# A change to a kernel

A Trainium2 kernel in raw Bass. Each change is traced through the code before it is run; then its result is given, and at the end why.

## The kernel

This version passes the check below. Parts that the changes do not touch are left out, as marked.

~~~python
from contextlib import ExitStack
import concourse.bass as bass
from concourse import mybir
P = 128
F32 = mybir.dt.float32
BF16 = mybir.dt.bfloat16
U32 = mybir.dt.uint32
I32 = mybir.dt.int32
ALU = mybir.AluOpType
ACT = mybir.ActivationFunctionType
X_AXIS = mybir.AxisListType.X
S = 512
TT = S // P
E = 128
H = 16
D = E // H
G = 4
HG = H // G
VW = 32
PARTS = 3
MAXROW = 96
HALF = P // 2
SLAB = PARTS * D
MAX_ROWS = (MAXROW, 32)
STACK_DMAS = 14
# ... lines 26 to 31 left out
QUADS = G * TT
UNITS = QUADS * HG
PSLOTS = 2 * HG
class Mem:
    def __init__(self, nc, ctx):
        self.nc, self.ctx = nc, ctx
    def sb(self, name, shape, dt=F32):
        return self.ctx.enter_context(self.nc.sbuf_tensor(name, shape, dt))
    def sem(self, name):
        return self.ctx.enter_context(self.nc.semaphore(name))
def stack_parts(sp, stacks, scratch, g, stacked, wanted=(0, 1)):
    for which in wanted:
        stack = stacks[which]
        for half in range(2):
            slots = g * HG + 2 * half
            base = which * PARTS * P * S + slots * S
            def copy(row, part, step, blocks):
                sp.dma_start(stack[row:row + blocks * D, slots:slots + 2, :].rearrange("p h t -> p (h t)"),
                             bass.AP(scratch.tensor, base + part * P * S, [[step * P * S, blocks], [H * S, D], [1, 2 * S]])
                             ).then_inc(stacked, 16)
            for i in range(PARTS):
                blocks = PARTS if half == 0 or i < PARTS - 1 else PARTS - 1
                if which == 0:
                    copy(HALF * half + SLAB * i, i, 0, blocks)
                else:
                    copy(HALF * half + SLAB * i, 0, 1, blocks)
            if half:
                copy(0, PARTS - 1, 0, 1)
def stack_part(eng, stack, scratch, g, which, n, stacked):
    half, i = divmod(n, PARTS) if n < 2 * PARTS else (1, PARTS)
    slots = g * HG + 2 * half
    blocks = 1 if i == PARTS else PARTS if half == 0 or i < PARTS - 1 else PARTS - 1
    row = 0 if i == PARTS else HALF * half + SLAB * i
    part = PARTS - 1 if i == PARTS else i if which == 0 else 0
    step = 0 if which == 0 else 1
    eng.dma_start(stack[row:row + blocks * D, slots:slots + 2, :].rearrange("p h t -> p (h t)"),
                  bass.AP(scratch.tensor, (which * PARTS + part) * P * S + slots * S, [[step * P * S, blocks], [H * S, D], [1, 2 * S]])
                  ).then_inc(stacked, 16)
def stack_max(sp, stack, rowmaxT, g, max_rows):
    for half in range(2):
        slots = g * HG + 2 * half
        for i in range(PARTS):
            row, src = MAX_ROWS[half] + i, (2 * i + half) * 2 * TT
            sp.dma_start(stack[row:row + 1, slots:slots + 2, :].rearrange("p h (t q) -> p (h t) q", q=P),
                         rowmaxT[src:src + 2 * TT, :]).then_inc(max_rows, 16)
# ... lines 77 to 85 left out
class Quantiser:
    def __init__(self, nc, tmp, step, rows, nblocks):
        self.nc, self.step, self.rows, self.nblocks = nc, step, rows, nblocks
# ... lines 89 to 95 left out
    def largest(self, src, part=0, parts=1):
# ... lines 97 to 123 left out
    def scales(self, eng, base, scaled):
        eng.wait_ge(self.step, (base + 1))
        eng.tensor_scalar(self.scale, self.amax, -1.0 / 6.0, -1e-12, ALU.mult, ALU.min).then_inc(scaled, 1)
# ... lines 127 to 136 left out
ST = STEP * TT
TILE = 128
# ... lines 139 to 144 stand in the diff
S_PAIRS = 2
T_BANKS_1 = 3
AHEAD = 10
class Uses:
    def __init__(self, NB, middle, end, ring_of, first, last, ahead, only, pairs):
        self.NB, self.ahead, self.only = NB, ahead, only
# ... lines 151 to 173 left out
    def due(self, table, s):
        found = []
        for kind, k, offset, *batches in table:
            b, rest = divmod(s - offset, QUADS)
# ... lines 178 to 183 left out
def expert_tiles(NB):
    most = 2 * NB * S // TILE + NE - 1
    return -(-most // PAIR) * PAIR
def spare_tiles(NB):
    return expert_tiles(NB) - 2 * NB * S // TILE
def layer_zero(nc, m, psum, dram, NB):
    wqk, wv, x = m["wqk0"], m["wv0"], m["x"]
    ident, ident_bf = m["ident"], m["ident_bf"]
    s_banks, t_banks, pv_bank = psum[0:S_BANKS], psum[S_BANKS:S_BANKS + T_BANKS], psum[7]
    scratch = dram["scratch"]
    LN = 7
    F = 12
    region, TC = routed_rows(NB), -(-expert_tiles(NB) // P)
    WIDTH = {b: 2 if b < NB - 2 else 1 for b in range(NB) if b % 2 or b >= NB - 2}
# ... lines 198 to 203 left out
    END = [("v", 0, -3), ("qk", 0, -14), ("qk", 1, -13), ("proj", 0, F + 21), ("gate", 0, F + 31), ("rank", 0, F + 36),
           ("count", 0, F + 39)]
    ACT_WORK = [("normalise2", 0, F + 26), ("normalise2", 1, F + 27), ("ratio", 0, F + 34)]
# ... lines 207 to 210 left out
    POOL_WORK = [("split_max", g, 4 * g + 4) for g in range(G)]
# ... lines 212 to 216 left out
    SP_WORK = [("max_out", g, 4 * g + 7) for g in range(G)] + [("parts", 0, -11), ("parts", 1, -9)]
# ... lines 218 to 220 left out
    ONLY = {kind: set(WIDTH) for kind in ("gate", "rank", "ratio", "best", "which", "chosen", "find", "before", "shares", "scatter")}
# ... lines 222 to 227 left out
    FIRST, LAST = -30, QUADS * (NB - 1) + F + 40
# ... lines 229 to 233 left out
    with ExitStack() as ctx:
        mem = Mem(nc, ctx)
        sb = lambda name, shape, dt=F32: mem.sb("l0_" + name, shape, dt)
        sem = lambda name: mem.sem("l0_" + name)
        q_stack, k_stack, v_aug = m["q_stack"], m["k_stack"], m["v_aug"]
# ... lines 239 to 243 left out
        rowmax = sb("rowmax", [P, 2, HG * TT])
        rowmax_parts = sb("rowmax_parts", [P, PARTS, HG * TT], BF16)
        rowmax_rest = sb("rowmax_rest", [P, HG * TT])
        rowmaxT = sb("rowmaxT", [PARTS * HG * TT, P], BF16)
# ... lines 248 to 257 left out
        in_step, before = sb("in_step", [P, NE]), sb("before", [P, NE], BF16)
        slot_f, slot = sb("slot_f", [P, ST * 2]), [sb(f"slot{i}", [P, ST * 2], I32) for i in range(2)]
        slots_f, experts_f = m["slots_f"], m["experts_f"]
        earlier, ones = sb("earlier", [P, P], BF16), sb("ones", [P, P], BF16)
# ... lines 262 to 269 left out
        s_mm, s_read, t_mm, t_read = sem("s_mm"), sem("s_read"), sem("t_mm"), sem("t_read")
        stats_done, ln_step, xn_ready = sem("stats_done"), sem("ln_step"), sem("xn_ready")
        split_step = [sem("q_split_step"), sem("k_split_step")]
        parts_out = [sem("q_parts_out"), sem("k_parts_out")]
# ... lines 274 to 276 left out
        stacked = [sem(f"stacked{g}") for g in range(G)]
        rowmax_step, max_rows = sem("rowmax_step"), sem("max_rows")
# ... lines 279 to 286 left out
        def group_end(kind, b, g):
            return at[(kind, QUADS * b + TT * g + TT - 1, HG - 1)] + 1
# ... lines 289 to 303 left out
        def zero(eng, stack, cleared, heads=slice(0, H)):
# ... lines 305 to 324 left out
            def first_queries(g):
                sp.wait_ge(parts_out[0], 16)
                sp.wait_ge(q_cleared[0], 1)
                if g == 1:
                    sp.wait_ge(stacked[0], 96)
                stack_half(sp, 0, g, 0)
# ... lines 331 to 553 left out
            def scores_for_max(a, j):
                b, quad = divmod(a, QUADS)
                g, t = divmod(quad, TT)
                h_ = g * HG + j
                if t == 0 and j == 0:
                    pe.wait_ge(stacked[g], 96 * (b + 1))
                if b < 2 and t == 0 and j == 0 and g == 0:
                    pe.wait_ge(q_cleared[b], 1)
                    pe.wait_ge(k_cleared[b], 3)
                bank = s_bank(("max", a, j))
                t = TT - 1 - t
                nc.tensor.matmul(bank[:, 0:keys(t)], q_stack[b % 2][0:MAXROW, h_, t * P:(t + 1) * P],
                                 k_stack[b % 2][0:MAXROW, h_, 0:keys(t)], start=True, stop=True).then_inc(s_mm, 1)
# ... lines 567 to 611 left out
            def turned_max(b, g):
                pe.wait_ge(rowmax_step, 4 * (b * G + g + 1))
                bank = t_bank(("rowmax", b, g))[:, :].bitcast(BF16)
                nc.tensor.transpose(bank[0:PARTS * HG * TT, 0:P], rowmax_parts[:, :, :].rearrange("p a n -> p (a n)"),
                                    ident_bf[:, :]).then_inc(t_mm, 1)
# ... lines 617 to 762 left out
            def first_keys(g):
                act.wait_ge(parts_out[1], 16)
                act.wait_ge(k_cleared[0], 3)
                if g == 1:
                    act.wait_ge(stacked[0], 96)
                stack_half(act, 0, g, 1)
# ... lines 769 to 813 left out
            def take_max(a, j):
                b, quad = divmod(a, QUADS)
                g, t = divmod(quad, TT)
                bank = written(("max", a, j))
                if t == 0 and j == 0 and b * G + g >= 2:
                    dve.wait_ge(rowmax_step, 4 * (b * G + g - 1))
                if a == 0 and j == 0:
                    dve.wait_ge(masks_set, 5)
                t = TT - 1 - t
                c = j * TT + t
                scores = bank[:, 0:keys(t)]
                nc.vector.tensor_tensor_reduce(scores, scores, m["mask_rows_q"][:, S - keys(t):S], 1.0, LOWEST,
                                               ALU.add, ALU.max, rowmax[:, g % 2, c:c + 1]).then_inc(s_read, 1)
# ... lines 827 to 1035 left out
def experts(nc, m, psum, dram, NB):
    ident = m["ident"]
    xT_bank, h_bank, y_bank = psum[0:2], psum[2:6], psum[6:8]
    NJ, BOTH = expert_tiles(NB) // PAIR, PAIR * TILE
    last_row = NE * routed_rows(NB) + (FIRST_TILES + spare_tiles(NB) - 1) * TILE
    CH, FIRST_SLOTS, CHUNKS_OF_SLOTS = NB * TT * 2, 0, 4
    weights4, turns = fp4_weights(dram), fp4_turns(m)
    FIRST_PART, PARTS4 = 3, 3
# ... lines 1044 to 1051 stand in the diff
        sb = lambda name, shape, dt=F32: mem.sb("experts_" + name, shape, dt)
        sem = lambda name: mem.sem("experts_" + name)
        rows = [sb(f"rows{k}", [P, PAIR, E]) for k in range(LANES)]
        w1_of, w1 = m["w1"].rearrange("p (e f) -> p e f", e=NE), [sb(f"w1_{k}", [P, PAIR, FC * P]) for k in range(LANES)]
# ... lines 1056 to 1059 left out
        rowsT = [sb(f"rowsT{k}", [P, BOTH]) for k in range(2)]
        slot_now, chosen_rows = sb("slot_now", [P, TT * 2], I32), sb("chosen_rows", [P, TT * 2, E])
        stats, mean_var, rstd = sb("stats", [P, TT, 6]), sb("mean_var", [P, TT, 2]), sb("rstd", [P, 4, TT])
        x, xn, xnT, wqk, wv, v_aug = m["x"], sb("xn", [P, TT, E]), m["xnT"], m["wqk1"], m["wv1"], m["v_aug"]
# ... lines 1064 to 1069 stand in the diff
        qk_parts = [free[:, S + which * PARTS * S // 2:S + (which + 1) * PARTS * S // 2].bitcast(BF16).rearrange("p (a n) -> p a n", a=PARTS)
                    for which in range(2)]
        fp4_tmp = {"scales": sb("fp4_scales", [P, 4, HID // BLOCK]), "quotient": sb("fp4_quotient", [P, HID]),
# ... lines 1073 to 1078 stand in the diff
        fp4_loaded, fp4_step, fp4_made = sem("fp4_loaded"), sem("fp4_step"), sem("fp4_made")
        fp4_scaled, fp4_sized, fp4_rounded = sem("fp4_scaled"), sem("fp4_sized"), sem("fp4_rounded")
        slot_step, queries_cleared = sem("slot_step"), sem("queries_cleared")
# ... lines 1082 to 1084 left out
        split_step, parts_out, stacked = m["split_step"], m["parts_out"], m["stacked"]
        stack_set, w1_copied = sem("stack_set"), sem("w1_copied")
# ... lines 1087 to 1099 left out
        def parts_of(which):
            return bass.AP(scratch.tensor, which * PARTS * P * S, [[S, P], [P * S, PARTS], [1, S]])
        def stack_early(eng, j, which):
            if j == STACK[which]:
# ... lines 1104 to 1111 stand in the diff
                k = j % LANES
                if j >= LANES:
                    sp.wait_ge(xT_mm, j - LANES + 1)
                for i in range(PAIR):
                    n = PAIR * j + i
                    row = sp.value_load(m["tile_row"][0:1, n:n + 1], min_val=0, max_val=last_row)
                    sp.dma_start(rows[k][:, i, :], dram["rows_in"][bass.DynSlice(row, TILE), :]).then_inc(loaded[k], 16)
            def store(j):
                k = j % LANES
                sp.wait_ge(y_ready, j + 1)
                sp.dma_start(dram["rows_out"][PAIR * j:PAIR * (j + 1)].rearrange("s p e -> p s e"), y[k][:, :, :]).then_inc(stored[k], 16)
            for j in range(3):
                load(j)
            for slot_, rows_, width, src in weights4:
                sp.dma_start(w4[0:rows_, slot_, 0:width], src).then_inc(fp4_loaded, 16)
# ... lines 1127 to 1132 stand in the diff
                    if j == PARTS_OUT[which]:
                        sp.wait_ge(split_step[which], 4)
                        sp.dma_start(parts_of(which), qk_parts[which]).then_inc(parts_out[which], 16)
                stack_early(sp, j, 0)
            for k in range(LANES):
                sp.wait_ge(stored[k], 16 * len(range(k, NJ, LANES)))
        @block.gpsimd
        def _(pool):
            def gather(b, k):
                if k == 0:
                    pool.wait_ge(slot_step, SLOT_STEPS)
                    if b == 0:
                        for lane in range(LANES):
                            pool.wait_ge(stored[lane], 16 * len(range(lane, FIRST_TILES * NE // PAIR, LANES)))
# ... lines 1147 to 1156 left out
            def factors(b):
# ... lines 1158 to 1169 left out
                nc.gpsimd.tensor_tensor(t, t, var, ALU.mult).then_inc(ln_step, 1)
                pool.wait_ge(ln_step, base + 4)
# ... lines 1172 to 1177 stand in the diff
                    pool.wait_ge(h_mm, 2 * (j - LANES + 1))
                for i in range(PAIR):
                    e = expert_of(pool, j, i)
                    nc.gpsimd.tensor_copy(w1[j % LANES][:, i, :], w1_of[:, e, :]).then_inc(w1_copied, 1)
                for b in range(2):
                    if 0 <= j - GATHER[b] < TT:
                        for k in range(2):
                            gather(b, 2 * (j - GATHER[b]) + k)
                    if j == FACTORS[b]:
# ... lines 1187 to 1192 stand in the diff
            def turned_rows(j):
# ... lines 1194 to 1202 stand in the diff
                if j >= 2:
                    pe.wait_ge(h_ready, 2 * (j - 1))
                for c in range(FC):
                    for i in range(PAIR):
                        at0 = c % 2 * BOTH + i * TILE
# ... lines 1208 to 1211 left out
            def expert_rows(j):
                if j >= 2:
                    pe.wait_ge(y_ready, j - 1)
                if turn_of(j) is not None:
                    slot_, c, cols, rows_, _ = turns[turn_of(j)]
# ... lines 1217 to 1222 stand in the diff
                    if kind == "xnT":
                        pe.wait_ge(xn_ready, b + 1)
                    elif half == 0:
                        pe.wait_ge(y_ready, XNT[0] + 2)
                    if kind in ("q", "k"):
                        nc.tensor.matmul(bank, wqk[:, "qk".index(kind), :], xnT[:, half * S // 2:(half + 1) * S // 2], start=True, stop=True)
# ... lines 1229 to 1234 left out
                for s in range(PAIR):
                    e = expert_of(pe, j, s)
                    for c in range(FC):
                        if s == 0 and c % 2 == 0:
                            pe.wait_ge(h_ready, 2 * j + c // 2 + 1)
                        last = nc.tensor.matmul(y_bank[j % 2][:, s * E:(s + 1) * E], hT[j % 2][:, c, s * P:(s + 1) * P],
                                                m["w2"][:, e, c, :], start=c == 0, stop=c == FC - 1)
                last.then_inc(y_mm, 1)
            for j in range(-2, NJ):
                if j == -1:
# ... lines 1245 to 1252 stand in the diff
        def _(act):
            act.wait_ge(m["experts_loaded"], 64)
            nc.scalar.activation(warm[:, :], m["b1"][:, 0, 0:1], ACT.Gelu)
            for j in range(NJ):
                pair = [expert_of(act, j, i) for i in range(PAIR)]
                if j >= 2:
                    act.wait_ge(y_mm, j - 1)
                for c in range(FC):
                    if c % 2 == 0:
                        act.wait_ge(h_mm, 2 * j + c // 2 + 1)
                    for i, e in enumerate(pair):
                        at0 = c % 2 * BOTH + i * TILE
                        last = nc.scalar.activation(hT[j % 2][:, c, i * TILE:(i + 1) * TILE],
                                                    h_bank[j % 2 * 2 + c // 2][:, at0:at0 + TILE], ACT.Gelu, bias=m["b1"][:, e, c:c + 1])
# ... lines 1267 to 1272 stand in the diff
            def quantise_weights(k, part):
# ... lines 1274 to 1276 left out
                if part == 0:
# ... lines 1278 to 1281 left out
                    quantiser.largest(w).then_inc(fp4_step, 1)
# ... lines 1283 to 1323 left out
            def first_rows(b, t):
                rows = chosen_rows[:, 2 * t:2 * t + 2, :]
# ... lines 1326 to 1355 left out
            def first_split(which, second):
                f, parts, step = qk_f[which], qk_parts[which], split_step[which]
                if second == 0:
                    dve.wait_ge(y_ready, (QUERIES, KEYS)[which] + 2)
                dve.wait_ge(step, 2 * second)
                nc.vector.tensor_copy(parts[:, second, :], f[:, :]).then_inc(step, 1)
                dve.wait_ge(step, 2 * second + 1)
                dst = parts[:, 2, :] if second else f[:, :]
                nc.vector.tensor_tensor(dst, f[:, :], parts[:, second, :], ALU.subtract).then_inc(step, 1)
            def take_early(j):
                kind, b, half = early_turn(j)
                bank = y_bank[j % 2][:, BOTH:2 * BOTH]
                if kind == "xnT":
                    nc.vector.tensor_copy(xnT[:, half * S // 2:(half + 1) * S // 2], bank)
                if kind in ("q", "k"):
# ... lines 1371 to 1380 stand in the diff
                nc.vector.memset(rows_of(0, HALF).bitcast(U32), 0).then_inc(stack_set, 1)
                if i < 2:
                    dve.wait_ge(stack_set, i + 1)
                    nc.vector.memset(rows_of(MAX_ROWS[1], MAX_ROWS[1] + PARTS).bitcast(F32), MINUS_ONES)
            for j in range(-2, NJ):
                if j + 2 < NJ:
# ... lines 1387 to 1393 stand in the diff
                    if turn_of(j) is not None:
                        _, _, cols, rows_, dst = turns[turn_of(j)]
                        nc.vector.tensor_copy(dst, y_bank[j % 2][0:cols, BOTH:BOTH + rows_])
                    if early_turn(j) is not None:
                        take_early(j)
                    if j >= LANES:
                        dve.wait_ge(stored[j % LANES], 16 * (j // LANES))
                    for i, e in enumerate(pair):
                        last = nc.vector.tensor_tensor(y[j % LANES][:, i, :], y_bank[j % 2][:, i * E:(i + 1) * E], m["b2"][:, e, :], ALU.add)
                    last.then_inc(y_ready, 1)
# ... lines 1404 to 1409 left out
                    for b in range(2):
                        if 0 <= j - ROWS[b] < TT:
                            first_rows(b, j - ROWS[b])
                        if j == NORMALISE[b]:
                            first_normalise(b)
# ... lines 1415 to 1422 stand in the diff
    s_pairs, t_banks, pv_bank = m["bank_pairs"], psum[4:4 + T_BANKS_1], psum[7]
    scratch = dram["scratch"]
    NC = len(CHUNKS)
    LN = 7
    F = AHEAD
# ... lines 1428 to 1431 left out
    EARLY, FULL, THIRD = set(range(NB - 2)), set(range(NB - 3)), {NB - 3}
    MIDDLE = [("rowmax", g, 4 * g + 6) for g in range(G)] + [
        ("xnT", 0, -15), ("xqT", 0, F + 32, EARLY), ("xqT", 0, F + 27, LATE)]
# ... lines 1435 to 1441 stand in the diff
            ("down", 0, F + 37, LATE), ("down", 1, F + 37, LATE)]
# ... lines 1443 to 1450 stand in the diff
    ACT_WORK += [("last_xsizes", i, F + 20, LAST_ONE) for i in range(2)] + [("last_hsizes", i, F + 23 + i, LAST_ONE) for i in range(2)]
# ... lines 1452 to 1462 left out
    POOL_WORK = [("split_max", g, 4 * g + 5) for g in range(G)]
# ... lines 1464 to 1470 stand in the diff
                  ("add_down", 0, F + 55, FULL), ("add_down", 0, F + 48, THIRD)]
# ... lines 1472 to 1486 stand in the diff
    with ExitStack() as ctx:
        mem = Mem(nc, ctx)
        sb = lambda name, shape, dt=F32: mem.sb("l1_" + name, shape, dt)
        sem = lambda name: mem.sem("l1_" + name)
        q_stack, k_stack, v_aug = m["q_stack"][::-1], m["k_stack"][::-1], m["v_aug"]
# ... lines 1492 to 1503 stand in the diff
        xn4, xq, xqT = sb("xn4", [P, TT * E]), sb("xq", [P, TT * E]), sb("xqT", [P, S])
# ... lines 1505 to 1507 left out
        s_mm, s_read, t_mm, t_read = sem("s_mm"), sem("s_read"), sem("t_mm"), sem("t_read")
# ... lines 1509 to 1515 stand in the diff
        x_step, x_scaled, x_sized, x_rounded, x_quant = sem("x_step"), sem("x_scaled"), sem("x_sized"), sem("x_rounded"), sem("x_quant")
# ... lines 1517 to 1535 left out
        def group_end(kind, b, g):
            return at[(kind, QUADS * b + TT * g + TT - 1, HG - 1 if kind == "exp" else 1)] + 1
# ... lines 1538 to 1540 left out
        def _(sp):
            def stack(b, g):
                for which in range(2):
                    sp.wait_ge(parts_out[which], 16 * (b + 1))
# ... lines 1545 to 1553 stand in the diff
                    sp.wait_ge(stacked[G - 1], 16 * STACK_DMAS * b)
                sp.dma_start(parts_of(which), qk_parts[which][:, :, :]).then_inc(parts_out[which], 16)
            def max_out(b, g):
                sp.wait_ge(t_read, at[("rowmax", b, g)] + 1)
                stack_max(sp, q_stack[b % 2], rowmaxT, g, max_rows)
# ... lines 1559 to 1562 left out
            def last_store(b, i):
                sp.wait_ge(s_read, at[("last_down", b, i)] + 1)
                sp.dma_start(out[b].rearrange("(t p) e -> p t e", p=P)[:, 2 * i:2 * i + 2, :],
                             half_of(result[:, b % 2, :], i).rearrange("p (t e) -> p t e", t=2)).then_inc(last_stored, 16)
            for s in slots:
                for kind, b, k in due(SP_WORK, s):
                    if kind == "max_out":
# ... lines 1570 to 1577 stand in the diff
                        store(b)
                    if kind == "last_store":
# ... lines 1580 to 1584 left out
        def _(pool):
# ... lines 1586 to 1595 left out
            def combine(b, part):
                pair = chosen_rows[:, :, :].rearrange("p (t k) e -> p t k e", k=2)
# ... lines 1598 to 1634 left out
            def split(b, which):
                f, parts, step = qk_f[which], qk_parts[which], split_step[which]
                base = 4 * b
                pool.wait_ge(t_read, at[("qk", b, which)] + 1)
                if b >= 1:
                    pool.wait_ge(parts_out[which], 16 * b)
                nc.gpsimd.tensor_scalar(parts[:, 0, :], f[:, :], 1.0, 0.0, ALU.mult, ALU.add).then_inc(step, 1)
                pool.wait_ge(step, base + 1)
                nc.gpsimd.tensor_tensor(f[:, :], f[:, :], parts[:, 0, :], ALU.subtract).then_inc(step, 1)
                pool.wait_ge(step, base + 2)
                nc.gpsimd.tensor_scalar(parts[:, 1, :], f[:, :], 1.0, 0.0, ALU.mult, ALU.add).then_inc(step, 1)
                pool.wait_ge(step, base + 3)
                nc.gpsimd.tensor_tensor(parts[:, 2, :], f[:, :], parts[:, 1, :], ALU.subtract).then_inc(step, 1)
# ... lines 1648 to 1658 stand in the diff
                pool.wait_ge(rowmax_step, 4 * n + 2)
                nc.gpsimd.tensor_copy(parts[:, 1, :], rest[:, :]).then_inc(rowmax_step, 1)
                pool.wait_ge(rowmax_step, 4 * n + 3)
                nc.gpsimd.tensor_tensor(parts[:, 2, :], rest[:, :], parts[:, 1, :], ALU.subtract).then_inc(rowmax_step, 1)
            def add_x(b):
                pool.wait_ge(s_read, at[("out", b, G - 1)] + 1)
# ... lines 1665 to 1735 left out
        def _(pe):
# ... lines 1737 to 1746 left out
            def scores_for_max(a, pair):
                b, quad = divmod(a, QUADS)
                g, t = divmod(quad, TT)
                if t == 0 and pair == 0:
                    pe.wait_ge(stacked[g], 16 * STACK_DMAS * (b + 1))
                banks = s_pair(("max", a, pair))
                t = TT - 1 - t
                for half in range(2):
                    rows, h_ = slice(HALF * half, HALF * (half + 1)), g * HG + pair + 2 * half
                    last = nc.tensor.matmul(banks[:, half * S:(half + 1) * S], q_stack[b % 2][rows, h_, t * P:(t + 1) * P],
                                            k_stack[b % 2][rows, h_, :], start=True, stop=True)
                last.then_inc(s_mm, 1)
            def scores_for_exp(a, j):
                b, quad = divmod(a, QUADS)
                g, t = divmod(quad, TT)
                h_ = g * HG + j
# ... lines 1763 to 1796 left out
            def turned_max(b, g):
                pe.wait_ge(rowmax_step, 4 * (b * G + g + 1))
                bank = t_bank(("rowmax", b, g))[:, :].bitcast(BF16)
                nc.tensor.transpose(bank[0:PARTS * HG * TT, 0:P], rowmax_parts[:, :, :].rearrange("p a n -> p (a n)"),
                                    ident_bf[:, :]).then_inc(t_mm, 1)
# ... lines 1802 to 1872 left out
            def last_down(b, i):
                pe.wait_ge(t_read, at[("last_turn", b, (i, NC - 1))] + 1)
                pair = s_pair(("last_down", b, i))
# ... lines 1876 to 1925 left out
        def _(act):
# ... lines 1927 to 1934 left out
            def read(kind, b, k):
# ... lines 1936 to 1967 left out
                if kind == "down":
                    if b >= 2:
                        act.wait_ge(stored[b % 2], 16 * (b // 2))
                    nc.scalar.copy(result[:, b % 2, k * S // 2:(k + 1) * S // 2], bank[:, 0:S // 2]).then_inc(t_read, 1)
                if kind == "last_xqT":
                    act.wait_ge(s_mm, at[("up", b - 1, 1)] + 1)
                    nc.scalar.copy(xqT[:, 2 * k * P:(2 * k + 2) * P], bank[:, 0:2 * P]).then_inc(t_read, 1)
# ... lines 1975 to 1977 left out
                if kind == "last_turn":
# ... lines 1979 to 1981 left out
                    nc.scalar.copy(hqT[0:r, chunk, 2 * i * P:(2 * i + 2) * P], bank[0:r, 0:2 * P]).then_inc(t_read, 1)
            def take_out(b, g):
                act.wait_ge(pv_done, QUADS * b + (g + 1) * TT)
                n = b * G + g
# ... lines 1986 to 1994 stand in the diff
                    act.wait_ge(x_rounded, b)
# ... lines 1996 to 2006 left out
            for s in slots:
                for j in range(HG):
# ... lines 2009 to 2012 left out
                    if j == 1 and uses.exp_quad(s - 2) is not None and uses.exp_quad(s - 2) % TT == TT - 1:
                        take_out(*divmod(uses.exp_quad(s - 2) // TT, G))
                    if uses.exp_quad(s) is not None:
                        exp(uses.exp_quad(s), j)
                for kind, b, k in due(END, s):
# ... lines 2018 to 2025 stand in the diff
                        xw.sizes(act, QUANT_STEPS * b, x_sized)
# ... lines 2027 to 2037 left out
        def _(dve):
# ... lines 2039 to 2041 left out
            def take_max(a, pair):
                b, quad = divmod(a, QUADS)
                g, t = divmod(quad, TT)
                banks = written(("max", a, pair))
                if t == 0 and pair == 0 and b * G + g >= 2:
                    dve.wait_ge(rowmax_step, 4 * (b * G + g - 1))
                largest = rowmax[:, g % 2, :].rearrange("p (k i t) -> p i k t", k=2, t=TT)[:, pair, :, TT - 1 - t]
                nc.vector.tensor_reduce(largest, banks[:, :].rearrange("p (k n) -> p k n", k=2), X_AXIS, ALU.max).then_inc(s_read, 1)
# ... lines 2050 to 2112 left out
            def last_x(b, i):
                w, src = last_xw[i], half_of(xn4, i)
# ... lines 2115 to 2129 left out
            def last_h(b, i):
                w, src = last_hw[i], half_of(h, i)
# ... lines 2132 to 2199 left out
def build(nc, ins, out, NB):
    with ExitStack() as ctx:
        mem = Mem(nc, ctx)
        dram = dict(ins)
        dram["rows_in"] = nc.dram_tensor("rows_in", [NE * routed_rows(NB) + (FIRST_TILES + spare_tiles(NB)) * TILE, E], F32, kind="Internal").ap()
        dram["rows_out"] = nc.dram_tensor("rows_out", [expert_tiles(NB), TILE, E], F32, kind="Internal").ap()
        dram["b1_by_expert"] = dram["b1"].rearrange("p (e c) -> p e c", e=NE)
        dram["scratch"] = nc.dram_tensor("scratch", [2, PARTS, P, S], BF16, kind="Internal").ap()
        m = {
            "x": mem.sb("x_res", [P, NB, S]),
            "ident": mem.sb("ident", [P, P]), "ident_bf": mem.sb("ident_bf", [P, P], BF16),
# ... lines 2211 to 2219 left out
        m["q_stack"] = [mem.sb(f"q_stack{i}", [P, H, S], BF16) for i in range(2)]
        m["k_stack"] = [mem.sb(f"k_stack{i}", [P, H, S], BF16) for i in range(2)]
        m["v_aug"] = [mem.sb(f"v_aug{i}", [P, TT, H, VW]) for i in range(2)]
        m["slots"] = mem.sb("slots", [P, NB * TT * 2], I32)
        m["shares"] = mem.sb("shares", [P, NB * TT * 2])
# ... lines 2225 to 2230 stand in the diff
        m["stacked"] = [mem.sem(f"l1_stacked{g}") for g in range(G)]
        m["x_loaded"] = [mem.sem(f"x_loaded{i}") for i in range(4)]
        m["experts_loaded"] = mem.sem("experts_loaded")
        m["bank_pairs"] = [ctx.enter_context(nc.psum_tensor(f"pair{i}", [P, 2 * S], F32)) for i in range(2)]
        psum = [pair[:, k * S:(k + 1) * S] for pair in m["bank_pairs"] for k in range(2)]
        psum += [ctx.enter_context(nc.psum_tensor(f"bank{i}", [P, S], F32)) for i in range(4, 8)]
        with ExitStack() as until_experts:
            mem = Mem(nc, until_experts)
# ... lines 2239 to 2278 left out
~~~

## The check

Each version is built for the chip and then run in the instruction-level simulator with its race detector on. The run must end, and the outputs must be finite and agree with the reference within bounds. A version can fail by a data race, a semaphore race, a deadlock, NaN or inf, wrong values, a read of memory that it has not written, or a refusal by the build. The simulator fills memory that was never written with NaN and refuses most reads of bytes that still belong to an earlier tile.

## Change 1, to the kernel above

~~~diff
--- before.py
+++ after.py
@@ -139,6 +139,7 @@
 PAIR = 2
 FIRST_TILES = 8
 RUNS = 2 * NE
+EARLY_QUADS = 8
 LANES = 4
 S_BANKS = 3
 T_BANKS = 4
@@ -1044,8 +1045,9 @@
     SLOT_STEPS, LN = 7 + 5 * CHUNKS_OF_SLOTS, 7
     FIRST_TURN = FIRST_PART + PARTS4 * len(weights4) + 4
     FIRST_STACK = FIRST_PART + PARTS4 * len(weights4)
-    GATHER, ROWS, FACTORS, NORMALISE = (38, 46), (36, 51), (45, 60), (42, 57)
-    XNT, KEYS, QUERIES, VALUES = (43, 58), 45, 47, 49
+    GATHER, ROWS, FACTORS, NORMALISE = (38, 46), (36, 51), (45, 59), (42, 56)
+    XNT, KEYS, QUERIES, VALUES = (43, 57), 45, 47, 49
+    MAXIMA = expert_tiles(NB) // PAIR - EARLY_QUADS
     SPLIT, PARTS_OUT, STACK = (49, 47), (52, 50), (53, 52)
     with ExitStack() as ctx:
         mem = Mem(nc, ctx)
@@ -1064,6 +1066,7 @@
         q_stack, k_stack, scratch = m["q_stack"][1], m["k_stack"][1], dram["scratch"]
         hT = [sb(f"hT{k}", [P, FC, BOTH]) for k in range(2)]
         y = [sb(f"y{k}", [P, PAIR, E]) for k in range(LANES)]
+        rowmax, rowmax_parts, rowmax_rest, rowmaxT = m["rowmax"], m["rowmax_parts"], m["rowmax_rest"], m["rowmaxT"]
         w4 = sb("fp4_w", [P, len(weights4), HID])
         free = w4[:, :, :].rearrange("p k n -> p (k n)")
         qk_f = [free[:, 0:S], sb("k_f", [P, S])]
@@ -1073,6 +1076,8 @@
                    "rounder": sb("fp4_rounder", [P, HID])}
         loaded = [sem(f"loaded{k}") for k in range(LANES)]
         stored = [sem(f"stored{k}") for k in range(LANES)]
+        max_made, max_taken, max_turned, max_copied = sem("max_made"), sem("max_taken"), sem("max_turned"), sem("max_copied")
+        rowmax_step, max_rows = m["rowmax_step"], m["max_rows"]
         xT_mm, xT_ready = sem("xT_mm"), sem("xT_ready")
         h_mm, h_ready = sem("h_mm"), sem("h_ready")
         y_mm, y_ready = sem("y_mm"), sem("y_ready")
@@ -1104,8 +1109,14 @@
                 eng.wait_ge(parts_out[which], 16)
                 eng.wait_ge(stack_set, 3)
             if 0 <= j - STACK[which] < STACK_DMAS:
-                g, n = divmod(j - STACK[which], STACK_DMAS // 2)
-                stack_part(eng, (q_stack, k_stack)[which], scratch, g, which, n, stacked[g])
+                for i in range(2):
+                    g, n = divmod(2 * (j - STACK[which]) + i, STACK_DMAS // 2)
+                    stack_part(eng, (q_stack, k_stack)[which], scratch, g, which, n, stacked[g])
+        def rows_bank(j):
+            return xT_bank[j % 2][:, 0:BOTH] if j <= MAXIMA else y_bank[j % 2][:, BOTH:2 * BOTH]
+        def max_of(j, pair):
+            g, t = divmod(j - MAXIMA, TT)
+            return g, TT - 1 - t, 2 * (j - MAXIMA) + pair
         @block.sync
         def _(sp):
             def load(j):
@@ -1127,6 +1138,9 @@
             for j in range(NJ + 1):
                 if j + 3 < NJ:
                     load(j + 3)
+                if j == NJ:
+                    sp.wait_ge(max_copied, 1)
+                    stack_max(sp, q_stack, rowmaxT, 0, max_rows)
                 if j >= 1:
                     store(j - 1)
                 for which in range(2):
@@ -1172,6 +1186,20 @@
                 nc.gpsimd.tensor_scalar(t, t, -0.5, 1.5, ALU.mult, ALU.add).then_inc(ln_step, 1)
                 pool.wait_ge(ln_step, base + 5)
                 nc.gpsimd.tensor_tensor(r, r, t, ALU.mult).then_inc(ln_step, 1)
+            def clear_queries(half):
+                rows = m["q_stack"][0][HALF * (1 - half):HALF * (2 - half), :, :].rearrange("p (g j) t -> p g (j t)", j=HG)
+                pool.wait_ge(w1_copied, PAIR * NJ)
+                nc.gpsimd.memset(rows[:, :, 2 * half * S:2 * (half + 1) * S].bitcast(U32), 0).then_inc(queries_cleared, 1)
+            def split_first_max():
+                src, parts, rest = rowmax[:, 0, :], rowmax_parts, rowmax_rest
+                pool.wait_ge(max_taken, 2 * TT)
+                nc.gpsimd.tensor_copy(parts[:, 0, :], src).then_inc(rowmax_step, 1)
+                pool.wait_ge(rowmax_step, 1)
+                nc.gpsimd.tensor_tensor(rest[:, :], src, parts[:, 0, :], ALU.subtract).then_inc(rowmax_step, 1)
+                pool.wait_ge(rowmax_step, 2)
+                nc.gpsimd.tensor_copy(parts[:, 1, :], rest[:, :]).then_inc(rowmax_step, 1)
+                pool.wait_ge(rowmax_step, 3)
+                nc.gpsimd.tensor_tensor(parts[:, 2, :], rest[:, :], parts[:, 1, :], ALU.subtract).then_inc(rowmax_step, 1)
             pool.wait_ge(m["experts_loaded"], 64)
             for j in range(NJ):
                 if j >= LANES:
@@ -1187,6 +1215,10 @@
                         factors(b)
             for i in range(TT):
                 pool.wait_ge(gathered[i], 64)
+            for half in range(2):
+                clear_queries(half)
+                pool.wait_ge(queries_cleared, half + 1)
+            split_first_max()
         @block.tensor
         def _(pe):
             pe.wait_ge(m["experts_loaded"], 64)
@@ -1194,9 +1226,30 @@
                 pe.wait_ge(loaded[j % LANES], 16 * PAIR * (j // LANES + 1))
                 if j >= 2:
                     pe.wait_ge(xT_ready, j - 1)
+                if j > MAXIMA:
+                    pe.wait_ge(y_ready, j - 3)
                 for s in range(PAIR):
-                    last = nc.tensor.transpose(xT_bank[j % 2][:, s * P:(s + 1) * P], rows[j % LANES][:, s, :], ident[:, :])
+                    last = nc.tensor.transpose(rows_bank(j)[:, s * P:(s + 1) * P], rows[j % LANES][:, s, :], ident[:, :])
                 last.then_inc(xT_mm, 1)
+            def scores_for_max(j, pair):
+                g, t, n = max_of(j, pair)
+                if n == 0:
+                    pe.wait_ge(xT_ready, MAXIMA + 1)
+                else:
+                    pe.wait_ge(max_taken, n)
+                if n % (2 * TT) == 0:
+                    pe.wait_ge(stacked[g], 16 * STACK_DMAS)
+                for half in range(2):
+                    part, h_ = slice(HALF * half, HALF * (half + 1)), g * HG + pair + 2 * half
+                    last = nc.tensor.matmul(m["bank_pairs"][0][:, half * S:(half + 1) * S], q_stack[part, h_, t * P:(t + 1) * P],
+                                            k_stack[part, h_, :], start=True, stop=True)
+                last.then_inc(max_made, 1)
+            def turned_max():
+                pe.wait_ge(rowmax_step, 4)
+                pe.wait_ge(y_ready, NJ - 1)
+                bank = y_bank[NJ % 2][:, BOTH:2 * BOTH].bitcast(BF16)
+                nc.tensor.transpose(bank[0:PARTS * HG * TT, 0:P], rowmax_parts[:, :, :].rearrange("p a n -> p (a n)"),
+                                    m["ident_bf"][:, :]).then_inc(max_turned, 1)
             def hidden(j):
                 pe.wait_ge(xT_ready, j + 1)
                 pe.wait_ge(w1_copied, PAIR * (j + 1))
@@ -1217,6 +1270,8 @@
                     pe.wait_ge(fp4_made, len(weights4))
                     nc.tensor.transpose(y_bank[j % 2][0:cols, BOTH:BOTH + rows_], w4[0:rows_, slot_, c:c + cols],
                                         ident[0:rows_, 0:rows_])
+                if MAXIMA < j + 2 < NJ:
+                    pe.wait_ge(xT_ready, j + 3)
                 if early_turn(j) is not None:
                     kind, b, half = early_turn(j)
                     bank = y_bank[j % 2][:, BOTH:2 * BOTH]
@@ -1245,8 +1300,14 @@
                     hidden(0)
                 if j + 2 < NJ:
                     turned_rows(j + 2)
+                if j >= MAXIMA:
+                    scores_for_max(j, 0)
                 if 0 < j + 1 < NJ:
                     hidden(j + 1)
+                if j >= MAXIMA:
+                    scores_for_max(j, 1)
+                if j == NJ - 1:
+                    turned_max()
                 if j >= 0:
                     expert_rows(j)
         @block.scalar
@@ -1267,6 +1328,8 @@
                     if c % 2:
                         last.then_inc(h_ready, 1)
                 stack_early(act, j, 1)
+            act.wait_ge(max_turned, 1)
+            nc.scalar.copy(rowmaxT[:, :], y_bank[NJ % 2][:, BOTH:2 * BOTH].bitcast(BF16)[0:PARTS * HG * TT, 0:P]).then_inc(max_copied, 1)
         @block.vector
         def _(dve):
             dve.wait_ge(m["experts_loaded"], 64)
@@ -1371,10 +1434,12 @@
                     nc.vector.tensor_copy(qk_f["qk".index(kind)][:, half * S // 2:(half + 1) * S // 2], bank)
                 if kind == "v":
                     nc.vector.tensor_copy(v_aug[0][:, 2 * half:2 * half + 2, :, 0:D], bank.rearrange("p (t h d) -> p t h d", t=2, h=H))
-            def clear_queries(half):
-                rows = m["q_stack"][0][HALF * (1 - half):HALF * (2 - half), :, :].rearrange("p (g j) t -> p g (j t)", j=HG)
-                dve.wait_ge(w1_copied, PAIR * NJ)
-                nc.vector.memset(rows[:, :, 2 * half * S:2 * (half + 1) * S].bitcast(U32), 0).then_inc(queries_cleared, 1)
+            def take_max(j, pair):
+                g, t, n = max_of(j, pair)
+                dve.wait_ge(max_made, n + 1)
+                largest = rowmax[:, g % 2, :].rearrange("p (k i t) -> p i k t", k=2, t=TT)[:, pair, :, t]
+                nc.vector.tensor_reduce(largest, m["bank_pairs"][0][:, :].rearrange("p (k n) -> p k n", k=2), X_AXIS, ALU.max
+                                        ).then_inc(max_taken, 1)
             def upper_constants(i):
                 stack = (*m["k_stack"], m["q_stack"][1])[i]
                 rows_of = lambda first, end: stack[first:end, :, :].rearrange("p (g j) t -> p g (j t)", j=HG)[:, :, 2 * S:4 * S]
@@ -1387,7 +1452,10 @@
                     dve.wait_ge(xT_mm, j + 3)
                     if j >= 0:
                         dve.wait_ge(h_mm, 2 * (j + 1))
-                    nc.vector.tensor_copy(rowsT[j % 2][:, :], xT_bank[j % 2][:, 0:BOTH]).then_inc(xT_ready, 1)
+                    nc.vector.tensor_copy(rowsT[j % 2][:, :], rows_bank(j + 2)).then_inc(xT_ready, 1)
+                if j >= MAXIMA:
+                    for pair in range(2):
+                        take_max(j, pair)
                 if j >= 0:
                     pair = [expert_of(dve, j, i) for i in range(PAIR)]
                     dve.wait_ge(y_mm, j + 1)
@@ -1415,8 +1483,6 @@
                     for which in range(2):
                         if 0 <= j - SPLIT[which] < 2:
                             first_split(which, j - SPLIT[which])
-                    if 0 <= j - (NJ - 3) < 2:
-                        clear_queries(j - (NJ - 3))
 def layer_one(nc, m, psum, dram, NB, out):
     wqk, wv, x = m["wqk1"], m["wv1"], m["x"]
     ident, ident_bf = m["ident"], m["ident_bf"]
@@ -1435,7 +1501,7 @@
     MIDDLE += [("turn", k, at_, batches) for at_, batches in ((F + 44, EARLY), (F + 36, LATE)) for k in range(NC)]
     MIDDLE += [("last_xqT", i, F + 22 + i, LAST_ONE) for i in range(2)]
     MIDDLE += [("last_turn", (i, k), F + 25 + 2 * i, LAST_ONE) for i in range(2) for k in range(NC)]
-    END = [("out", g, F + 4 * g + 6) for g in range(G)] + [("v", 0, 0), ("qk", 0, -9), ("qk", 1, -8)] + [
+    END = [("out", g, F + 4 * g + 6) for g in range(G)] + [("v", 0, 0), ("qk", 0, -9, set(range(2, NB))), ("qk", 0, -8, {1}), ("qk", 1, -8)] + [
         (kind, k, at_, batches) for at_, batches in ((F + 33, EARLY), (F + 28, LATE))
         for kind, k in (("gate", 0), ("gate", 1), ("up", 0), ("gate", 2), ("gate", 3), ("up", 1))]
     END += [("down", 0, F + 45, EARLY), ("down", 1, F + 53, FULL), ("down", 1, F + 46, THIRD),
@@ -1443,8 +1509,7 @@
     END += [(kind, k, F + 22 + i, LAST_ONE) for i in range(2)
             for kind, k in (("last_gate", 2 * i), ("last_gate", 2 * i + 1), ("last_up", i))]
     END += [("last_down", i, F + 26 + i, LAST_ONE) for i in range(2)]
-    ACT_WORK = [("first_keys", g, 3 * (g - 2)) for g in range(2, G)]
-    ACT_WORK += [
+    ACT_WORK = [
         ("normalise4", 0, F + 24, EARLY), ("xsizes", 0, F + 27, EARLY), ("hsizes", 0, F + 36, EARLY),
         ("normalise4", 0, F + 24, LATE), ("xsizes", 0, F + 25, LATE), ("hsizes", 0, F + 29, LATE),
         ("last_warm", 0, F + 17, LAST_ONE), ("last_normalise", 0, F + 20, LAST_ONE)]
@@ -1464,7 +1529,7 @@
     POOL_WORK += [("gather", k, -30 + (0, 1, 3, 4)[k // 2]) for k in range(2 * TT)]
     POOL_WORK += [("combine", 0, -22), ("combine", 1, -21), ("factors", 0, -19), ("normalise", 0, -17),
                   ("split", 0, -8), ("split", 1, -7)]
-    POOL_WORK += [("third_gather", k, -27 + (0, 1, 3, 4)[k // 2]) for k in range(2 * TT)]
+    POOL_WORK += [("third_gather", k, -24 + k // TT) for k in range(2 * TT)]
     POOL_WORK += [("add_x", 0, F + 21, EARLY), ("add_x", 0, F + 21, LATE),
                   ("factors4", 0, F + 23, EARLY), ("factors4", 0, F + 23, LATE), ("factors4", 0, F + 20, LAST_ONE)]
     POOL_WORK += [("xscales", 0, F + 26, EARLY), ("xq", 0, F + 30, EARLY), ("hscales", 0, F + 34, EARLY), ("hq", 0, F + 39, EARLY),
@@ -1472,15 +1537,13 @@
     POOL_WORK += [("xscales", 0, F + 25, LATE), ("xq", 0, F + 26, LATE), ("hscales", 0, F + 29, LATE), ("hq", 0, F + 31, LATE),
                   ("last_hq", 0, F + 25, LAST_ONE)]
     SP_WORK = [("max_out", g, 4 * g + 7) for g in range(G)] + [("parts", 0, -6), ("parts", 1, -5)]
-    SP_WORK += [("first_queries", g, 3 * (g - 2)) for g in range(2, G)]
     SP_WORK += [("stack", g, (-4, -2, 1, 5)[g]) for g in range(G)] + [("store", 0, F + 56, FULL), ("store", 0, F + 49, THIRD), ("store", 0, F + 40, LATE)]
     SP_WORK += [("last_store", i, F + 28 + i, LAST_ONE) for i in range(2)]
-    ONLY = {kind: {0} for kind in ("first_keys", "first_queries")}
-    ONLY["third_gather"] = {2}
+    ONLY = {"third_gather": {2}}
     ONLY["gather"] = set(range(3, NB))
     ONLY.update({kind: set(range(2, NB)) for kind in ("combine", "stats", "factors", "normalise", "xnT")})
     ONLY.update({kind: set(range(1, NB)) for kind in ("qk", "v", "split", "parts", "stack")})
-    FIRST, LAST = 0, QUADS * (NB - 1) + F + 41
+    FIRST, LAST = EARLY_QUADS, QUADS * (NB - 1) + F + 41
     uses = Uses(NB, MIDDLE, END, RING, FIRST, LAST, F, ONLY, True)
     at, due = uses.at, uses.due
     slots = range(FIRST, LAST)
@@ -1492,12 +1555,9 @@
         probs = sb("probs", [P, PSLOTS, S])
         stats, mean_var, rstd = sb("stats", [P, TT, 6]), sb("mean_var", [P, TT, 2]), sb("rstd", [P, 4, TT])
         xn, xnT = sb("xn", [P, TT, E]), m["xnT"]
+        rowmax, rowmax_parts, rowmax_rest, rowmaxT = m["rowmax"], m["rowmax_parts"], m["rowmax_rest"], m["rowmaxT"]
         qk_f = [sb("q_f", [P, S]), sb("k_f", [P, S])]
         qk_parts = [sb("q_parts", [P, PARTS, S], BF16), sb("k_parts", [P, PARTS, S], BF16)]
-        rowmax = sb("rowmax", [P, 2, HG * TT])
-        rowmax_parts = sb("rowmax_parts", [P, PARTS, HG * TT], BF16)
-        rowmax_rest = sb("rowmax_rest", [P, HG * TT])
-        rowmaxT = sb("rowmaxT", [PARTS * HG * TT, P], BF16)
         oT, recip, attn = sb("oT", [P, S]), sb("recip", [P, TT * HG]), sb("attn", [P, 2, TT, E])
         slot_now, chosen_rows = sb("slot_now", [P, TT * 2], I32), sb("chosen_rows", [P, TT * 2, E])
         stats4, mean_var4, rstd4 = sb("stats4", [P, TT, 6]), sb("mean_var4", [P, TT, 2]), sb("rstd4", [P, 4, TT])
@@ -1509,7 +1569,7 @@
         stats_done, ln_step, xn_ready, slot_copied, combined = (
             m[n] for n in ("stats_done", "ln_step", "xn_ready", "slot_copied", "combined"))
         split_step, parts_out, stacked = m["split_step"], m["parts_out"], m["stacked"]
-        rowmax_step, max_rows = sem("rowmax_step"), sem("max_rows")
+        rowmax_step, max_rows = m["rowmax_step"], m["max_rows"]
         pv_done, oT_ready, recip_done, x_done = sem("pv_done"), sem("oT_ready"), sem("recip_done"), sem("x_done")
         gathered = sem("gathered")
         stats4_done, ln4_step, xn4_ready = sem("stats4_done"), sem("ln4_step"), sem("xn4_ready")
@@ -1545,9 +1605,6 @@
                 if b >= 2:
                     sp.wait_ge(t_mm, group_end("exp", b - 2, g))
                 stack_parts(sp, (q_stack[b % 2], k_stack[b % 2]), scratch, g, stacked[g])
-            def first_queries(g):
-                sp.wait_ge(parts_out[0], 16)
-                stack_parts(sp, (q_stack[0], k_stack[0]), scratch, g, stacked[g], (0,))
             def parts(b, which):
                 sp.wait_ge(split_step[which], 4 * (b + 1))
                 if which == 0 and b >= 1:
@@ -1570,8 +1627,6 @@
                         max_out(b, k)
                     if kind == "parts":
                         parts(b, k)
-                    if kind == "first_queries":
-                        first_queries(k)
                     if kind == "stack":
                         stack(b, k)
                     if kind == "store":
@@ -1648,11 +1703,12 @@
             def split_max(b, g):
                 n = b * G + g
                 src, parts, rest = rowmax[:, g % 2, :], rowmax_parts, rowmax_rest
-                pool.wait_ge(s_read, group_end("max", b, g))
-                if n >= 1:
+                if n * TT >= EARLY_QUADS:
+                    pool.wait_ge(s_read, group_end("max", b, g))
+                if n >= 2:
                     before = divmod(n - 1, G)
                     pool.wait_ge(t_mm, at[("rowmax", *before)] + 1)
-                    pool.wait_ge(rowmax_step, 4 * n)
+                pool.wait_ge(rowmax_step, 4 * n)
                 nc.gpsimd.tensor_copy(parts[:, 0, :], src).then_inc(rowmax_step, 1)
                 pool.wait_ge(rowmax_step, 4 * n + 1)
                 nc.gpsimd.tensor_tensor(rest[:, :], src, parts[:, 0, :], ALU.subtract).then_inc(rowmax_step, 1)
@@ -1986,9 +2042,6 @@
                 if n >= 1:
                     act.wait_ge(s_mm, at[("out", *divmod(n - 1, G))] + 1)
                 nc.scalar.copy(oT[:, :], pv_bank[:, :]).then_inc(oT_ready, 1)
-            def first_keys(g):
-                act.wait_ge(parts_out[1], 16)
-                stack_parts(act, (q_stack[0], k_stack[0]), scratch, g, stacked[g], (1,))
             def normalise4(b):
                 act.wait_ge(ln4_step, LN * (b + 1))
                 if b >= 1:
@@ -2018,8 +2071,6 @@
                     if RING[kind] == "t":
                         read(kind, b, k)
                 for kind, b, k in due(ACT_WORK, s):
-                    if kind == "first_keys":
-                        first_keys(k)
                     if kind == "normalise4":
                         normalise4(b)
                     if kind == "xsizes":
@@ -2225,6 +2276,10 @@
         m["tile_row"], m["tile_expert"] = (mem.sb(n, [P, -(-expert_tiles(NB) // P) * P], I32) for n in ("tile_row", "tile_expert"))
         m["fill_at"] = mem.sb("fill_at", [P, NE], I32)
         m["xnT"] = mem.sb("xnT", [P, S])
+        m["rowmax"], m["rowmax_rest"] = mem.sb("rowmax", [P, 2, HG * TT]), mem.sb("rowmax_rest", [P, HG * TT])
+        m["rowmax_parts"] = mem.sb("rowmax_parts", [P, PARTS, HG * TT], BF16)
+        m["rowmaxT"] = mem.sb("rowmaxT", [PARTS * HG * TT, P], BF16)
+        m["rowmax_step"], m["max_rows"] = mem.sem("l1_rowmax_step"), mem.sem("l1_max_rows")
         for name in ("stats_done", "ln_step", "xn_ready", "slot_copied", "combined"):
             m[name] = mem.sem("l1_" + name)
         m["split_step"], m["parts_out"] = ([mem.sem(f"l1_{n}_{name}") for n in "qk"] for name in ("split_step", "parts_out"))
~~~

### Trace

1. Hunks in order.
 - `EARLY_QUADS = 8` is new.
 - FACTORS, NORMALISE and XNT for b=1 move one step earlier, and `MAXIMA = NJ - 8`.
 - `experts` takes rowmax buffers from `m` and adds semaphores max_made, max_taken, max_turned and max_copied.
 - `stack_early` issues two DMAs per step.
 - `rows_bank` and `max_of` are new. SP gets a `stack_max` at j == NJ.
 - Pool takes over `clear_queries` and gains `split_first_max`.
 - PE gets two score matmul pairs per step into `bank_pairs[0]`, one transpose, and rows moved into y_bank right halves. ACT copies rowmaxT, and DVE gains `take_max`.
 - `layer_one` starts at slot 8. first_keys and first_queries go, qk 0 of batch 1 moves to -8, third_gather moves to -24, and the `split_max` waits change.
 - `build` allocates the shared buffers.

2. NJ in numbers. NB and NE are not printed. NB=16 with NE=8 gives 8·16+7 = 135, rounded to 136 tiles, so NJ=68 and MAXIMA=60. The shift of XNT[1] from 58 to 57 suits that: early turns end at j=58, and the first row turned into y_bank is tile 61, in loop 59. The counts below take these values; the semaphore relations hold for any NJ large enough.

3. Do rows in y_bank collide with expert output? In loop 59, `turned_rows(61)` writes y_bank[1] columns 256:512 after `pe.wait_ge(y_ready, j - 3)`, which is 58. Tiles 0..57 are then read, including early turn 57, which DVE copies before the final add. DVE may still be on tile 58, in y_bank[0], a different bank. Then `expert_rows(59)` writes y_bank[1]. Its start flags and writes would meet DVE's read of the rows, but `pe.wait_ge(xT_ready, j + 3)` = 62 covers tile 61. At j=65, tile 67 needs xT_ready 68. At j=66 and 67 no rows are turned. The turn_of transpose sits before this wait. Its last j is in unseen lines, but the q and k early turns reuse the w4 memory from j=45, so the fp4 turns have to be over well before 59.

4. Is `bank_pairs[0]` free of row tiles? psum[0:2] is both xT_bank and the pair. The last row tile there is 60, since `j <= MAXIMA`. n=0 waits xT_ready 61, meaning tiles 0..60 are copied. Later scores wait `max_taken, n`: n=1 after take 0, n=8 after eight takes, n=15 after fifteen. DVE waits `max_made, n + 1`. The single buffer strictly alternates, so no bank conflict arises.

5. Cycle hunt at j=60. PE runs turned_rows(62) (y_ready 59), scores n=0, hidden(61), scores n=1 (max_taken 1), then expert_rows(60) (xT_ready 63). DVE waits xT_mm 63 and h_mm 122 (hidden(60), from PE loop 59), copies, takes n=0 and n=1, then waits y_mm 61. Each of these DVE waits is met by an earlier PE instruction. hidden(61) needs tile 61 copied, which is DVE loop 59. Its Pool copy waits on h_mm several tiles back. ACT needs only earlier y_mm values and the h_mm counts of hidden(60). At j=67 the row stages are gone and the same chain runs. No cycle.

6. Stack DMAs. For q, j=53..66 issue indices 0..27; for k, j=52..65. With `divmod(..., 7)` each group gets 7 from each side, so stacked[g] reaches 224. Group 0's q DMAs end at j=56 and group 1's at j=59. PE waits for 224 in loop 60 and, at n=8, in loop 64. SP issues these after at most y_ready 59, so the wait can be met. In the wait on groups 2 and 3, layer one still finds 224, and the removed first_* helpers supplied exactly those DMAs. Their parts_out waits are kept at `j == STACK[which]`.

7. Which stack rows do the scores read? Half 0 reads rows 0..63 of slots 0:2; copies cover rows 0..71. Half 1 reads rows 64..127 of slots 2:4; copies cover 64..87, 88..111 and 112..127. Nothing unwritten is read. `stack_max` writes q rows 96..98 in slots 0:2 and 32..34 in slots 2:4, outside the rows read for those slots. Its rows in slots 2:4 were zeroed before stack_set 3.

8. The first maximum. Pool waits `max_taken, 2 * TT` = 8, when rowmax[:,0] is complete; group 1 goes to rowmax[:,1]. The Pool steps are chained 1, 2, 3 and PE waits 4. Pool touches only SBUF here. The Trainium skill's PSUM page bars it from PSUM, and none is touched. Before that come its gathered waits and two memsets over whole uint32 words, each with its own semaphore wait.

9. turned_max. PE in loop 67 waits y_ready 67, so tile 66 is out of y_bank[0] (NJ%2 = 0). expert_rows(67) then uses y_bank[1]. The transpose takes bf16 in and writes bf16 out to 48 partitions by 128, an even unit-step run. ACT reads it after max_turned while DVE can only be reading y_bank[1]. By the Trainium skill's PSUM page, engines in different banks do not collide. SP then sends 6 DMAs, max_rows 96. SP's pending store(67) blocks nobody who feeds max_copied.

10. Normalise order for b=1. Rows run at j=51..54. Pool's step 59 waits h_mm 112, hidden(55), which PE runs in loop 54. DVE's step 56 can wait for the factors, and PE needs xn_ready at 57. Pool step 59 needs only DVE step 54's statistics. No ring.

11. Layer one from slot 8. Skipped: split_max(0,0) at 5, rowmax at 6 and max_out at 7, all done in experts. split_max(0,1) at 9 has n·TT = 4 < 8, so no s_read wait; it waits rowmax_step 4, and turned_max already read the parts. n=2 waits ("rowmax",0,1), present at slot 10, and quad 11's s_read. take_max for g=2 waits rowmax_step 4, for g=3 waits 8. Exp starts at slot 10. exp's max_rows wait is left out, but the shared semaphore continues at 96 per group.

12. Batch 1 and 2 timing. qk 0 and qk 1 both fall at slot 8, and split(1) at 8 and 9 finds them in `at`. parts(1,0) at slot 10 overwrites scratch: stacked[3] is awaited directly, groups 0 and 1 were awaited in experts, and group 2 by `scores_for_max(8, 0)` in slot 8, ahead of the END work if the unseen PE loop runs END last. third_gather falls at slots 8 and 9, and combine(2) at 10 and 11. Is a slot copy for batch 2 scheduled below slot 8? The gather body is left out, so this stays open.

13. Space and names. rowmax (128 B), rest (64), parts (96) and rowmaxT (256) add 544 bytes per partition to the earlier phases; the total cannot be formed. Four new semaphores are few against the 256 on the core, of which some are reserved.

14. Weighing. No fault follows from the printed lines. The riskiest access is the row transposes sharing y_bank with expert output, closed by `pe.wait_ge(y_ready, j - 3)` and `pe.wait_ge(xT_ready, j + 3)`. Remaining doubt lies in unseen scheduling tables starting at slot 8, where a skipped producer would mean a deadlock. The forecast is a pass.

Verdict before the run: it passes the check (chance of passing: 77 in 100).

### Result

The version passed the check. It also gave the right result on a Trainium2 chip.

## Why change 1 passed

A near version failed with a data race:

~~~text
PsumBankConflict: PSUM bank conflict (core 0): PE WRITE(bank7) and the earlier DVE READ(bank7) both use PSUM bank 7, partitions 0-31, and nothing orders them: the earlier instruction is DVE instruction #3138 and engine PE is only synchronized with DVE instructions through #3134.
Prior Instruction I-36978 : DVE TensorCopy wait:S[experts_h_mm]>=120 out=[dt.float32@experts_rowsT1_set:[[256, 128], [1, 256]]] in=[dt.float32@bank7_set+256:[[512, 128], [1, 256]]]  update:S[experts_xT_ready]++1
[cut]
~~~

From that version to this one:

~~~diff
--- before.py
+++ after.py
@@ -1139,5 +1139,5 @@
                 if j + 3 < NJ:
                     load(j + 3)
-                if j == NJ - 1:
+                if j == NJ:
                     sp.wait_ge(max_copied, 1)
                     stack_max(sp, q_stack, rowmaxT, 0, max_rows)
@@ -1218,4 +1218,5 @@
             for half in range(2):
                 clear_queries(half)
+                pool.wait_ge(queries_cleared, half + 1)
             split_first_max()
         @block.tensor
@@ -1246,5 +1247,5 @@
             def turned_max():
                 pe.wait_ge(rowmax_step, 4)
-                pe.wait_ge(xT_ready, NJ - 1)
+                pe.wait_ge(y_ready, NJ - 1)
                 bank = y_bank[NJ % 2][:, BOTH:2 * BOTH].bitcast(BF16)
                 nc.tensor.transpose(bank[0:PARTS * HG * TT, 0:P], rowmax_parts[:, :, :].rearrange("p a n -> p (a n)"),
@@ -1270,4 +1271,6 @@
                     nc.tensor.transpose(y_bank[j % 2][0:cols, BOTH:BOTH + rows_], w4[0:rows_, slot_, c:c + cols],
                                         ident[0:rows_, 0:rows_])
+                if MAXIMA < j + 2 < NJ:
+                    pe.wait_ge(xT_ready, j + 3)
                 if early_turn(j) is not None:
                     kind, b, half = early_turn(j)
@@ -1304,5 +1307,5 @@
                 if j >= MAXIMA:
                     scores_for_max(j, 1)
-                if j == NJ - 2:
+                if j == NJ - 1:
                     turned_max()
                 if j >= 0:
@@ -1326,7 +1329,6 @@
                         last.then_inc(h_ready, 1)
                 stack_early(act, j, 1)
-                if j == NJ - 2:
-                    act.wait_ge(max_turned, 1)
-                    nc.scalar.copy(rowmaxT[:, :], y_bank[NJ % 2][:, BOTH:2 * BOTH].bitcast(BF16)[0:PARTS * HG * TT, 0:P]).then_inc(max_copied, 1)
+            act.wait_ge(max_turned, 1)
+            nc.scalar.copy(rowmaxT[:, :], y_bank[NJ % 2][:, BOTH:2 * BOTH].bitcast(BF16)[0:PARTS * HG * TT, 0:P]).then_inc(max_copied, 1)
         @block.vector
         def _(dve):
~~~

The place most easily broken is y_bank, where late row tiles now share a bank with expert output. `rows_bank(61)` is `y_bank[1]`, bank 7, columns 256:512, and `expert_rows(59)` writes columns 0:256 of that same bank. Before that, PE's waits on DVE's own semaphores reach only `y_ready` 58 and, in `hidden(60)`, `xT_ready` 61; neither these nor its `loaded`, `w1_copied` and `h_ready` waits cover DVE's copy of tile 61. `if MAXIMA < j + 2 < NJ: pe.wait_ge(xT_ready, j + 3)` asks for 62 and does cover it.

The near version lacked that line. Its message shows a DVE TensorCopy waiting `experts_h_mm` >= 120, so j = 59, reading `bank7_set+256` into `rowsT1`: the copy of tile 61. PE was synchronized with DVE only through #3134, and the read was #3138. The PE instruction is not named; it is likely the first `y_bank[1]` matmul of `expert_rows(59)`.

The columns are disjoint, so the deciding rule is the bank rule. The message states it, and the Trainium skill's PSUM page agrees: two engines in one bank and quadrant collide. The opposite direction is kept by `pe.wait_ge(y_ready, j - 3)`. The near version on a chip: not run.

The trace in hindsight. The forecast was right. Step 3 decided it: it found the shared bank and the `xT_ready` wait that the near version lacked.
Step 3 is false in "the q and k early turns reuse the w4 memory from j=45": k goes to the separate `k_f`; q reuses w4 from `QUERIES` = 47.
Step 9 is false in "DVE can only be reading y_bank[1]": `take_max` n=15 may still read `bank_pairs[0]`, also a different bank.
Step 2 guessed NB and NE; the message's tile 61 fits MAXIMA = 60. Steps 10 and 12 leaned on left-out bodies. Step 11 did not close what orders Pool's read of group 1's maxima after `max_taken` 16; no printed line does. The pass settles these doubts, and the slot-8 tables, for the tested run.

To carry over. When a change moves a tile into the unused columns of a PSUM bank that another stream writes, and its reader is signalled before the next write there, check that the writing engine waits for that reader before its next write to the same bank and quadrant.
